# A change to a kernel

A Trainium2 kernel in raw Bass for eight cores. Each change is traced through the code before it is run; then its result is given, and at the end why.

## The inputs

From the reference program:

~~~python
kernel_name = 'mk_decoder_postln_d2_seqx_r8_97d042'
~~~

The reference program's inputs, by name, type and shape, before any split over the cores:

~~~text
x: float32 [32, 100, 256]
ctx_512: float32 [32, 1444, 64]
L0_attn_Wq: float32 [256, 256]
L0_attn_bq: float32 [256]
L0_attn_Wk: float32 [256, 256]
L0_attn_bk: float32 [256]
L0_attn_Wv: float32 [256, 256]
L0_attn_bv: float32 [256]
L0_attn_Wo: float32 [256, 256]
L0_attn_bo: float32 [256]
L0_xattn_Wq: float32 [256, 256]
L0_xattn_Wkv_expand: float32 [512, 64]
L0_xattn_Wout: float32 [256, 256]
L0_ffn_W1: float32 [1024, 256]
L0_ffn_W2: float32 [256, 1024]
L1_attn_w_norm: float32 [256]
L1_attn_w_qkv: float32 [384, 256]
L1_attn_w_out: float32 [256, 256]
L1_xattn_Wq: float32 [2048, 256]
L1_xattn_w_kc_q: float32 [16, 128, 192]
L1_xattn_w_kc_kv: float32 [16, 128, 64]
L1_xattn_W_qr: float32 [16, 192, 64]
L1_xattn_W_kr: float32 [16, 64, 64]
L1_xattn_Wo: float32 [256, 2048]
L1_ffn_w_gate: float32 [1024, 256]
L1_ffn_w_up: float32 [1024, 256]
L1_ffn_w_down: float32 [256, 1024]
~~~

## The kernel

This version passes the check below. Parts that the changes do not touch are left out, as marked.

~~~python
from contextlib import ExitStack
import numpy as np
import concourse.bass as bass
from concourse import mybir
F32 = mybir.dt.float32
F16 = mybir.dt.float16
BF16 = mybir.dt.bfloat16
ALU = mybir.AluOpType
ACT = mybir.ActivationFunctionType
AX = mybir.AxisListType
P = 128
CORES = 8
BY_BATCH = ("x", "ctx_512")
SLOTS = 4
HALF = SLOTS // 2
D = 256
DC = D // P
FF = 1024
FC = FF // P
LAT = 64
H0, HD0 = 16, 16
H1, KV1, HD1 = 32, 8, 8
HX, KX, QX, RX = 16, 128, 192, 64
QH = QX // 2
NKEY = 1444
NCH = 12
KP = -(-NKEY // NCH)
LASTK = NKEY - (KP - 1) * NCH
EPS = 1e-5
MAGIC = 12582912.0
QMAX, QMIN = 32767.0, -32768.0
ACT_SCALE = 0.1
PART1 = 4 * HD1
NEG = -1.0e30
HPB = 4
VROWS = P // HPB
SUM_ROW = HD0
NPIECE = 3
UH = 4
UNITS = HX // UH
PAIRS = NCH // 2
CPIECE = NCH // NPIECE
FRONT = (["xT0", "qk0", "v0", "kv_x0", "out_a0", "ln1", "xT1", "q_x0"]
         + [("x0", r, half) for r in range(H0 // HPB) for half in ("scores", "turn", "values")] + ["x0_pause", ("x0", H0 // HPB, "last")]
         + ["oT1", "out_x0", "ln2", "xT2", "hid_a", "hid_pause", "hid_b", "out_f0", "ln3", "normed", "quant_x",
            "quant_xT", "qkv1", "rope", "low1", "qT1", "kT1", "kT1_pause"]
         + [("a1", r, half) for r in range(H1 // HPB) for half in ("scores", "turn", "values")] + ["a1_pause", ("a1", H1 // HPB, "last")]
         + ["quant_o", "quant_oT", "out_a1"])
LAG = 1
LONG_LAG = 3
GROW = "hid_a"
SHRINK = "quant_xT"
STARTS = [t for t, stage in enumerate(FRONT) if not isinstance(stage, tuple) or stage[2] == "turn" or stage[1:] == (0, "scores")]
GROUPS = [FRONT[lo:hi] for lo, hi in zip(STARTS, STARTS[1:] + [len(FRONT)])]
def group_of(stage):
    return next(g for g, group in enumerate(GROUPS) if stage in group)
def lag_of(g):
    grown = max(0, g - group_of(GROW) + 1)
    shrunk = max(0, g - group_of(SHRINK) + 1)
    return max(LAG, min(LONG_LAG, LAG + grown) - shrunk)
def front_order():
    taken = 0
    for g in range(len(GROUPS)):
        for stage in GROUPS[g]:
            for j in range(HALF):
                yield stage, j
        while taken < g + 1 - lag_of(g):
            for stage in GROUPS[taken]:
                for j in range(HALF, SLOTS):
                    yield stage, j
            taken += 1
LATE = [stage for group in GROUPS[len(GROUPS) - LAG:] for stage in group]
def chunk_keys(c):
    return KP if c < LASTK else KP - 1
def chunk_at(c):
    return c * KP if c < LASTK else LASTK * KP + (c - LASTK) * (KP - 1)
def shape_constants(T):
    ident = np.eye(P, dtype=np.float32)
    causal = np.where(np.tril(np.ones((T, T), bool)), 0.0, NEG).astype(np.float32)
    def heads_of_rows(width):
        return (np.arange(P)[:, None] // width == np.arange(P // width)[None, :]).astype(np.float32)
    def picked(hd):
        picks = np.zeros((P, HPB, hd + 1), np.float32)
        for h in range(HPB):
            for d in range(hd):
                picks[h * VROWS + d, h, d] = 1.0
            picks[h * VROWS + SUM_ROW, h, hd] = 1.0
        return picks
# ... lines 89 to 91 left out
    cos1 = np.tile(np.concatenate([c, c], 1), (1, H1 + KV1)).astype(np.float32)
    sin1 = np.tile(np.concatenate([-s, s], 1), (1, H1 + KV1)).astype(np.float32)
# ... lines 94 to 101 left out
def decoder_kernel(nc, a):
    B, T, _ = a["x"].shape
    assert B == SLOTS and T <= P and HPB * T <= 512
    UQ = UH * T
    HU = UQ // 2
    with ExitStack() as ctx:
        def sb(name, shape, dt=F32):
            return ctx.enter_context(nc.sbuf_tensor(name, shape, dt))
        sems = {}
        def sem(name):
            if name not in sems:
                sems[name] = ctx.enter_context(nc.semaphore(name))
            return sems[name]
        ident = sb("ident_sb", [P, P])
        ident_b = sb("ident_b", [P, P], BF16)
        ident_h = sb("ident_h", [P, P], F16)
        ident_m = sb("ident_m", [P, P], F16)
        ones = sb("ones", [P, P])
        mhalf = sb("mhalf", [P, 1])
        eps = sb("eps", [P, 1])
# ... lines 122 to 142 left out
        NQKV = (H1 + 2 * KV1) * HD1
# ... lines 144 to 149 left out
        def per_slot(name, shape, dt=F32):
            return [sb(f"{name}{j}", shape, dt) for j in range(SLOTS)]
# ... lines 152 to 166 left out
        out_raw = per_slot("out_raw", [T, HPB * (HD0 + 1)])
        score_room = sb("scores", [P, SLOTS, HPB * T])
        scores = [score_room[0:T, j].rearrange("t (h k) -> t h k", h=HPB) for j in range(SLOTS)]
        rowmax = per_slot("rowmax", [T, HPB])
        rowsum = per_slot("rowsum", [T, HPB])
# ... lines 172 to 186 left out
        kblock1 = [b[:].bitcast(F16)[:, :, :, 0:T] for b in kblock]
        normed = attn
        x, y, xTx = xf, attn, xT
        xstat = per_slot("xstat", [T, 16])
# ... lines 191 to 214 left out
        def part(rows, *shape):
            n = int(np.prod(shape))
            at = used[0]
            used[0] += n
            views = [r[0:rows, at:at + n] for r in room]
            if len(shape) == 2:
                views = [w.rearrange("p (a b) -> p a b", a=shape[0]) for w in views]
            return views
# ... lines 223 to 229 left out
        qrkr = part(QH, 2, LAT)
        cqk = part(KX, LAT)
        psum = ctx.enter_context(nc.psum_tensor("psum", [P, 8, 512], F32))
        SCORE = (0, 1)
        ACC = 2
        WORK = (3, 4, 5, 6, 7)
        LATE_BANKS = (5, 6, 7)
        front_bank = [psum[:, b, :] for b in (0, 5, 6, 7)]
        PVC = HPB * T
        def group_keys(j):
            return rot[j][:, H1 * HD1:].rearrange("t (g d) -> t g d", g=KV1).unsqueeze(2)\
                .broadcast_to([T, KV1, H1 // KV1, HD1])
        block = ctx.enter_context(nc.Block())
        table_loads = [(rows0, a["rows0"]), (rows1, a["rows1"]), (picks0, a["picks0"]), (picks1, a["picks1"]), (causal, a["causal"])]
        a0_loads = [(b_a0, a["a0_biases"]), (w_a0_all, a["a0_weights"]), (bo, a["L0_attn_bo"])]
        a1_loads = [(w_qkv, a["L1_attn_w_qkv"].rearrange("(c p) e -> p c e", p=P)),
                    (w_out, a["L1_attn_w_out"].rearrange("(c p) e -> p c e", p=P))]
        x0_loads = [(w_x0kv, a["L0_xattn_Wkv_expand"]),
                    (w_x0q, a["L0_xattn_Wq"].rearrange("(c p) e -> p c e", p=P)),
                    (w_x0o, a["L0_xattn_Wout"].rearrange("(c p) e -> p c e", p=P))]
        f0_loads = [(w_f0a, a["L0_ffn_W1"].rearrange("(c p) e -> p c e", p=P)),
                    (w_f0b, a["L0_ffn_W2"].rearrange("(c p) e -> p c e", p=P))]
        rotary_loads = [(cosx, a["cosx"]), (sinx, a["sinx"]), (cos1, a["cos1"]), (sin1, a["sin1"]),
                        (w_norm, a["L1_attn_w_norm"].to_broadcast([T, D]))]
        late_loads = [(w_f1g[:], a["L1_ffn_w_gate"].rearrange("(c p) e -> p c e", p=P)),
                      (w_f1u, a["L1_ffn_w_up"].rearrange("(c p) e -> p c e", p=P)),
                      (w_f1d[:], a["L1_ffn_w_down"].rearrange("(c p) e -> p c e", p=P))]
        ROTATE_AT = [FRONT[FRONT.index(first) + n] for first in (("x0", H0 // HPB - 1, "turn"), ("a1", 0, "turn"))
                     for n in range(4)]
        ROTATE_STEPS = range(6, 30, 3)
        ROUND_AT = "hid_b"
        PREP_FROM = "ln3"
        PREP_TO = "out_a1"
        PREP_SLOTS = (1, 3)
        prep_points = [(stage, j) for stage, j in front_order() if j in PREP_SLOTS
                       and FRONT.index(PREP_FROM) <= FRONT.index(stage) < FRONT.index(PREP_TO)]
        PREPARE = {prep_points[n * len(prep_points) // (3 * HX)]: n for n in range(3 * HX)}
        assert len(PREPARE) == 3 * HX
        def half_sem(name, j):
            return sem(f"{name}_{'ab'[j // HALF]}")
        def need(eng, name, j, r=0, R=1):
            eng.wait_ge(sem(name), j * R + r + 1)
        step_count = {"vector_step": 0, "pool_step": 0}
        def after_step(eng, name):
            step_count[name] += 1
            eng.wait_ge(sem(name), step_count[name])
        def need_round(eng, name, j, r, R):
            eng.wait_ge(half_sem(name, j), r * HALF + j % HALF + 1)
        EARLY_KEYS = {(("a1", 2 * n, "values"), SLOTS - 1): n for n in range(NPIECE)}
        EARLY_BANKS = (2, 4)
        def early_bank(n):
            return psum[:, EARLY_BANKS[n % len(EARLY_BANKS)], :]
        NORMS = ("ln1", "ln2", "ln3", "ln4")
        XNORMS = ("ln5", "final")
        def need_nth(eng, name, j, tag, tags):
            if tags is XNORMS:
                eng.wait_ge(sem(name), norm_order.index((tag, j, 0)) + 1)
            else:
                eng.wait_ge(half_sem(name, j), tags.index(tag) * HALF + j % HALF + 1)
        def norm_sem(name, j):
            return sem(name) if name.startswith("xnorm") else half_sem(name, j)
        NU = SLOTS * UNITS
        NPAIR = NU * PAIRS
        SUM_OPS = PAIRS
        def added(g):
            U, p = divmod(g, PAIRS)
            return U * SUM_OPS + max(p, 1)
        EARLY_HEADS = HX // 2 // UNITS * (UNITS - 1)
        MAXIMA = UH // 2 * NPIECE
        MAX_AT = (0, 1, 3, 4, MAXIMA, MAXIMA, MAXIMA)
        def maxima_of(U, lo, hi):
            return [("max", U, k) for k in range(lo, hi)]
        FFN = [("gate", 0), ("up", 0), ("gate", 1), ("up", 1)]
        def between(U, p):
            uses = []
            j, u = divmod(U, UNITS)
            if U + 1 < NU:
                uses += [maxima_of(U + 1, k, k + 1) for k in range(MAX_AT[p], MAX_AT[p + 1])]
            if p == 3 and u == 0 and j > 0:
                uses.append([("out", j - 1, 0)])
            if u == 1 and j > 0 and p == 0:
                uses.append([("flip", j - 1, 0)])
            if u == 1 and 0 < j < SLOTS - 1 and 0 < p <= len(FFN):
                uses.append([(FFN[p - 1][0], j - 1, FFN[p - 1][1])])
            if u == 2 and 0 < j < SLOTS - 1 and p == 1:
                uses.append([("down", j - 1, 0)])
            if u == UNITS - 2 and 1 <= p <= NPIECE and j < SLOTS - 1:
                uses.append([("keys", j + 1, p - 1)])
            if p == 0 and u == UNITS - 2 and j + 1 < SLOTS:
                uses.append([("turn", j + 1, 0)])
            return uses
        def unit_items(g):
            U, p = divmod(g, PAIRS)
            j, u = divmod(U, UNITS)
            uses = between(U, p)
            chunks = [("chunk", n, 0) for n in (2 * g + 2, 2 * g + 3) if n < NU * NCH]
            late = [("out_begin", j, 0)] if g == NPAIR - 2 else []
            if g in ROTATE_STEPS:
# ... lines 328 to 330 left out
            if p < PAIRS - 1:
                first, second, rest = uses[0] if uses else [], uses[1] if len(uses) > 1 else [], \
                    [use for group in uses[2:] for use in group]
                items = chunks[:1] + first + chunks[1:] + second + pairs
                items += [("sums", U - 1, 0)] if p == 1 and U >= 1 else []
                items += rest + late
            else:
                items = [("row", U + 1, 0)] if U + 1 < NU else []
                items += [("query", U + 2, 0)] if U + 2 < NU else []
                items += pairs + chunks[:1] + [("context", U, 0)] + chunks[1:] + everything + late
            if j > 0 and (u, p) in NORM_AT and (j < SLOTS - 1 or u == 0):
                items.append((NORM_AT[u, p], j - 1, 0))
            return items
        NORM_AT = {(0, 3): "ln5", (0, 4): "ln5_end", (2, 1): "final", (2, 3): "final_end"}
        def opening():
            late = [("front", j, stage) for stage in LATE for j in range(HALF, SLOTS)]
            ends = [("front_end", j, 0) for j in range(SLOTS)]
            return ends[:1] + [("turn", 0, 0)] + late + [("query", 0, 0)] + ends[1:] \
                + maxima_of(0, 0, MAXIMA) + [("row", 0, 0), ("query", 1, 0)] \
                + [("chunk", 0, 0), ("chunk", 1, 0)]
        def tail():
            i, j = SLOTS - 2, SLOTS - 1
            return [("sums", NU - 1, 0), ("gate", i, 0), ("up", i, 0), ("out", j, 0), ("ln5", j, 0), ("gate", i, 1),
                    ("up", i, 1), ("ln5_end", j, 0), ("flip", j, 0), ("down", i, 0), ("gate", j, 0), ("final", i, 0),
                    ("up", j, 0), ("final_end", i, 0), ("gate", j, 1), ("up", j, 1), ("down", j, 0), ("final", j, 0),
                    ("final_end", j, 0)]
        ITEMS = opening() + [x for g in range(NPAIR) for x in unit_items(g)] + tail()
        norm_order = [item for item in ITEMS if item[0] in XNORMS]
        USES = ("keys", "query", "max", "row", "sums", "out", "flip", "gate", "up", "down", "turn")
        numbers = {x: n for n, x in enumerate(x for x in ITEMS if x[0] in USES and x[:2] != ("turn", 0))}
        BY_ACT = ("row", "turn", "flip")
        act_count = {x: n + 1 for n, x in enumerate(x for x in numbers if x[0] in BY_ACT)}
        dve_count = {x: n + 1 for n, x in enumerate(x for x in numbers if x[0] not in BY_ACT)}
        def released(eng, item):
            if item in act_count:
                eng.wait_ge(sem("act_read"), act_count[item])
            else:
                eng.wait_ge(sem("dve_read"), dve_count[item])
        switch = ITEMS.index(("front_end", SLOTS - 1, 0))
        before, last_in, bank_of, first_use = {}, {}, {}, {}
        held = None
        for at, item in enumerate(ITEMS):
            if item in numbers and item not in bank_of or item[0] == "out_begin":
                free = [b for b in WORK if b != held and (at > switch or b not in LATE_BANKS)]
                banks = [(b, b + 1) for b in free if b + 1 in free] if item[0] == "max" else [(b,) for b in free]
                banks = min(banks, key=lambda both: (max(last_in.get(b, (-1,))[0] for b in both), both))
# ... lines 377 to 383 left out
        def work_bank(item):
            banks = bank_of[item]
            return psum[:, banks[0]:banks[-1] + 1, :] if len(banks) > 1 else psum[:, banks[0], :]
        @block.sync
        def _(sp):
# ... lines 389 to 391 left out
            def load(pairs, name):
                for dst, src in pairs:
                    sp.dma_start(dst[:], src).then_inc(sem(name), 16)
            load(a0_loads, "a0_weights")
            load(table_loads, "tables")
            load(a1_loads, "a1_weights")
            load(x0_loads, "x0_weights")
            def load_head(h):
                i = h % 2
                if h >= 2:
                    sp.wait_ge(sem("head_weights_used"), h - 1)
                for dst, src in ((w128_h[i], a["head_w128"][h]), (w96_h[i], a["head_w96"][h]), (w64_h[i], a["head_w64"][h])):
                    sp.dma_start(dst, src).then_inc(sem(f"head_weights{i}"), 16)
            for h in range(2):
                load_head(h)
            load(f0_loads, "f0_weights")
            load(rotary_loads, "rotary")
            sp.wait_ge(sem("tables_set"), 1)
            full = (KP - 1) * NCH
            for j in range(SLOTS):
                sp.dma_start(ctx_tok[j][0:KP - 1, :, :], a["ctx_512"][j, 0:full, :].rearrange("(p c) d -> p c d", c=NCH))\
                    .then_inc(sem("ctx_in"), 16)
                sp.dma_start(ctx_tok[j][KP - 1:KP, 0:LASTK, :], a["ctx_512"][j, full:NKEY, :]
                             .rearrange("(p c) d -> p c d", c=LASTK)).then_inc(sem("ctx_in"), 16)
            for h in range(2, HX):
                load_head(h)
            for j in (HALF - 1, SLOTS - 1):
                need(sp, "out_f0", j)
            for dst, src in late_loads:
                sp.dma_start(dst, src).then_inc(sem("late_weights"), 16)
            for j in range(SLOTS):
                need(sp, "final", j)
                sp.dma_start(a["out"][j], y[j][:]).then_inc(sem("stored"), 16)
            sp.wait_ge(sem("stored"), 16 * B)
        @block.tensor
        def _(pe):
            def mm(out, lhsT, rhs, start=True, stop=True):
                return nc.tensor.matmul(out, lhsT, rhs, start=start, stop=stop)
            pe.wait_ge(sem("constants_set"), 1)
            pe.wait_ge(sem("x_in"), 48)
            def prepare_head(n):
                h, third = divmod(n, 3)
                i = h % 2
                at = h % 2 * LAT
                if third == 0:
                    pe.wait_ge(sem(f"head_weights{i}"), 16 * 3 * (h // 2 + 1))
                    if h >= 1:
                        pe.wait_ge(sem("head_stored"), h)
                    for c in range(2):
                        last = mm(psum[0:QH, 1, c * LAT:(c + 1) * LAT], qrT_h[i][:, c * QH:(c + 1) * QH], krT_h[i])
                    last.then_inc(sem("qrkr"), 1)
                elif third == 1:
                    mm(psum[at:at + LAT, 3, 0:D], kckv_h[i], woT_h[i])
                    pe.wait_ge(sem("qrkr_sb"), h + 1)
                    for c in range(2):
                        last = mm(psum[0:KX, 1, 2 * LAT:3 * LAT], kcqT_h[i][:, c, :], qrkr[i][:, c, :], c == 0, c == 1)
                    last.then_inc(sem("cqk"), 1)
                else:
                    pe.wait_ge(sem("cqk_sb"), h + 1)
                    for c in range(DC):
                        last = mm(psum[:, 3, D + c * LAT:D + (c + 1) * LAT], wq_h[i][:, c * P:(c + 1) * P], cqk[i])
                    last.then_inc(sem("head_weights_used"), 1)
            def flip(out, src, dtype=F32):
                for c in range(DC):
                    last = nc.tensor.transpose(out[:, c * T:(c + 1) * T], src[:, c * P:(c + 1) * P],
                                               (ident if dtype == F32 else ident_b)[0:T, 0:T])
                return last
            def project(out, lhsT, rhs, chunks):
                for c in range(chunks):
                    last = mm(out, lhsT[:, c, :], rhs[:, c, :], c == 0, c == chunks - 1)
                return last
            def feature_major(out, w, src, cols):
                for n, m in enumerate(cols):
                    for c in range(DC):
                        last = mm(out[:, n * T:(n + 1) * T], w[:, c, m * P:(m + 1) * P], src[:, c, :],
                                  c == 0, c == DC - 1)
                return last
            def attention_round(j, stage):
                tag, r, half = stage
                heads, groups, hd, picks = (H0, H0, HD0, picks0) if tag == "x0" else (H1, KV1, HD1, picks1)
                R = heads // HPB
                bank = front_bank[j]
                if half == "scores":
                    if r == 0:
                        need(pe, "x0_qT" if tag == "x0" else "kT1_sb", j)
# ... lines 477 to 479 left out
                    need_round(pe, tag + "_kblock", j, r, R)
                    mm(bank[0:T, 0:HPB * T], ident_b[0:T, 0:T], mask[:], True, False)
                    if tag == "x0":
                        last = mm(bank[0:T, 0:HPB * T], qT[j][:, r // (P // HD0 // HPB), :],
                                  kblock[j][:, r % 2, :, :], False, True)
                    else:
                        last = mm(bank[0:T, 0:HPB * T], qpartsT[j][:, r, :], kblock1[j][:, r % 2, :, :], False, True)
                    last.then_inc(half_sem(tag + "_scores", j), 1)
                elif half == "values":
# ... lines 489 to 491 left out
                    for h in range(HPB):
                        last = mm(bank[h * VROWS:(h + 1) * VROWS, PVC:PVC + T], vaug[j][:, (r * HPB + h) * groups // heads, :],
                                  probsT[j][:, h, :])
                    last.then_inc(half_sem(tag + "_values", j), 1)
                else:
                    if half == "turn":
                        need_round(pe, tag + "_shifted", j, r, R)
                        for h in range(HPB):
                            last = nc.tensor.transpose(bank[0:T, h * T:(h + 1) * T], scores[j][:, h, :],
                                                       ident[0:T, 0:T])
                    if r > 0:
                        need_round(pe, tag + "_outT", j, r - 1, R)
                        last = mm(bank[0:T, PVC:PVC + HPB * (hd + 1)], outT[j], picks[:].rearrange("p h d -> p (h d)"))
                    last.then_inc(half_sem(tag + "_turned", j), 1)
            def front(j, stage):
# ... lines 507 to 509 left out
                elif stage == "xT0":
                    mm(bank[0:LAT, DC * T:(DC + 1) * T], ctx_head[:, j, :], ident[0:T, 0:T])
                    flip(bank, xf[j]).then_inc(sem("xT0"), 1)
                elif stage == "qk0":
# ... lines 514 to 520 left out
                elif stage == "kv_x0":
                    need(pe, "phi_v", j, 1, 2)
                    pe.wait_ge(sem("x0_weights"), 16 * len(x0_loads))
                    for m in range(DC):
                        mm(bank[:, m * T:(m + 1) * T], w_x0kv[:, m * P:(m + 1) * P], ctx_headT[j][:])
                    mm(bank[0:T, DC * T:DC * T + D], ctx_headT[j][:], w_x0kv[:, D:2 * D]).then_inc(sem("kv_x0"), 1)
                elif stage == "out_a0":
                    need(pe, "context0", j)
                    need(pe, "x0_v", j)
                    mm(bank[0:T, 0:D], ones[0:1, 0:T], bo[0:1, :], True, False)
                    for c in range(DC):
                        last = mm(bank[0:T, 0:D], kv0[j][:, c, :], w_a0["Wo"][:, c, :], False, c == DC - 1)
                    last.then_inc(sem("out_a0"), 1)
                elif stage == "xT1":
# ... lines 535 to 557 left out
                elif stage == "out_f0":
                    need(pe, "gelu", j)
                    project(bank[0:T, 0:D], hid[j], w_f0b, FC).then_inc(sem("out_f0"), 1)
                elif stage == "quant_xT":
                    need(pe, "quant_x", j)
                    flip(bank.bitcast(BF16), quant[j], BF16).then_inc(sem("quant_xT"), 1)
                elif stage == "qkv1":
                    need(pe, "quant_xT_sb", j)
                    project(bank[0:T, 0:NQKV], quantT[j], w_qkv_i, DC).then_inc(sem("qkv1"), 1)
                elif stage in ("qT1", "kT1"):
                    need(pe, "low1", j)
                    if stage == "kT1":
                        need(pe, "qT1_sb", j)
                    src = (qparts if stage == "qT1" else kparts)[j][:].rearrange("t h s d -> t (h s d)")
                    for r in range(H1 // HPB):
                        last = nc.tensor.transpose(bank.bitcast(F16)[:, r * T:(r + 1) * T],
                                                   src[:, r * P:(r + 1) * P], ident_h[0:T, 0:T])
                    last.then_inc(sem(stage), 1)
                elif stage == "quant_oT":
                    need(pe, "quant_o", j)
                    flip(bank.bitcast(BF16), quant[j], BF16).then_inc(sem("quant_oT"), 1)
                elif stage == "out_a1":
                    need(pe, "quant_oT_sb", j)
                    project(bank[0:T, 0:D], quantT[j], w_out_i, DC).then_inc(sem("out_a1"), 1)
            def project_heads(out, j, first, end):
                pe.wait_ge(sem("unit_out"), j * UNITS + end * UNITS // (HX // 2))
                for h in range(first, end):
                    last = mm(out[0:T, 0:D], ctxn[h // UH][:, h % UH * T:(h % UH + 1) * T], out_w[:, h, :],
                              h == 0, h == HX // 2 - 1)
                return last
            def turn_keys(out, j, k):
                for c in range(k * CPIECE, (k + 1) * CPIECE):
                    K, at = chunk_keys(c), chunk_at(c) - chunk_at(k * CPIECE)
                    last = nc.tensor.transpose(out[0:LAT, at:at + K], key[j][0:K, c, :], ident[0:K, 0:K])
                return last
            def early_keys(k):
                need(pe, "keys_rotated", 0)
                if k >= len(EARLY_BANKS):
                    pe.wait_ge(sem("early_low"), k - len(EARLY_BANKS) + 1)
                turn_keys(early_bank(k), 0, k).then_inc(sem("early_keys"), 1)
            def take(item):
                for last in before[item]:
                    released(pe, last)
                if any(b in LATE_BANKS for b in first_use[item]):
                    need(pe, "ln4", SLOTS - 1)
                return work_bank(item)
            def score_chunk(n):
                U, c = divmod(n, NCH)
                j = U // UNITS
                if c == 0:
                    need(pe, "key_ones", j)
                    pe.wait_ge(sem("q_again"), U + 1)
                    released(pe, ("row", U, 0))
                if n >= len(SCORE):
                    pe.wait_ge(sem("chunk_exp"), n - len(SCORE) + 1)
                K, at = chunk_keys(c), chunk_at(c)
                out = psum[0:K, SCORE[n % len(SCORE)], 0:UQ]
                mm(out, keyT_hi[j][:, at:at + K], q_hl[U % 2][:], True, False)
                mm(out, keyT_lo[j][:, at:at + K], q_hm[U % 2][:], False, True).then_inc(sem("chunk_scores"), 1)
            def value_pair(g):
                U, p = divmod(g, PAIRS)
                pe.wait_ge(sem("chunk_exp"), (2 * g + 2))
                if p == 0 and U >= 1:
                    pe.wait_ge(sem("context_copied"), U)
                for s in range(2):
                    c = 2 * p + s
                    K = chunk_keys(c)
                    for half in range(2):
                        last = mm(psum[half * LAT:(half + 1) * LAT, ACC, 0:HU], key[U // UNITS][0:K, c, :],
                                  prob[g % 4][0:K, s, half * HU:(half + 1) * HU], c == 0, c == NCH - 1)
                last.then_inc(sem("pairs_used"), 1)
            def walk(items):
                for item in items:
                    what, i, k = item
                    if item == ("out", SLOTS - 1, 0):
                        out = work_bank(item)
                    elif item in numbers:
                        out = take(item)
                    if what == "front":
                        front(i, k)
                    elif what == "out_begin":
                        project_heads(take(("out", i, 0)), i, 0, EARLY_HEADS)
                    elif what == "chunk":
                        score_chunk(i)
                    elif what == "pair":
                        value_pair(i)
                    elif what == "turn":
                        need(pe, "ln4", i)
                        if i == 0:
                            flip(front_bank[0], x[i]).then_inc(sem("xT4"), 1)
                        else:
                            flip(out, x[i]).then_inc(sem("work_ready"), 1)
                    elif what == "keys":
                        need(pe, "keys_rotated", i)
                        turn_keys(out, i, k).then_inc(sem("work_ready"), 1)
                    elif what == "query":
                        j, u = divmod(i, UNITS)
                        if u < 2 and j == 0:
                            need(pe, "xT4_sb", j)
                        elif u < 2:
                            released(pe, ("turn", j, 0))
                        for pair in range(UH // 2):
                            h = u * UH + 2 * pair
                            for c in range(DC):
                                last = mm(out[:, pair * T:(pair + 1) * T],
                                          score_w[:, c, h:h + 2, :].rearrange("p h l -> p (h l)"),
                                          xTx[j][:, c, :], c == 0, c == DC - 1)
                        last.then_inc(sem("work_ready"), 1)
                    elif what == "max":
                        j = i // UNITS
                        if k == 0:
                            released(pe, ("query", i, 0))
                        heads, piece = k // NPIECE, k % NPIECE
                        lo, hi = chunk_at(piece * CPIECE), chunk_at((piece + 1) * CPIECE)
                        for s in range(2):
                            h = 2 * heads + s
                            last = mm(out[0:T, s, 0:hi - lo], q_hl[i % 2][:, h * T:(h + 1) * T], keyT_hi[j][:, lo:hi])
                        last.then_inc(sem("work_ready"), 1)
                    elif what == "row":
                        pe.wait_ge(sem("umax"), (i + 1))
                        for h in range(UH):
                            last = mm(out[LAT:LAT + 1, h * T:(h + 1) * T], umax[:, h:h + 1], ident_m[0:T, 0:T])
                        last.then_inc(sem("work_ready"), 1)
                    elif what == "sums":
                        if i < NU - 1:
                            pe.wait_ge(sem("prob_sum"), (i + 1) * SUM_OPS)
                            parts = [ptotal]
                        else:
                            pe.wait_ge(sem("prob_sum"), i * SUM_OPS + PAIRS - 2)
                            pe.wait_ge(sem("chunk_exp"), 2 * NPAIR)
                            parts = [psums[:, 0], psums[:, 1], prob[(NPAIR - 1) % 4][:, 0], prob[(NPAIR - 1) % 4][:, 1]]
                        for n, part_of in enumerate(parts):
                            K = KP if n < 2 else chunk_keys(NCH - 1)
                            for half in range(2):
                                last = mm(out[half * LAT:(half + 1) * LAT, 0:HU], ones[0:K, 0:LAT],
                                          part_of[0:K, half * HU:(half + 1) * HU], n == 0, n == len(parts) - 1)
                        last.then_inc(sem("work_ready"), 1)
                    elif what == "out":
                        project_heads(out, i, EARLY_HEADS if i == SLOTS - 1 else 0, HX // 2).then_inc(sem("work_ready"), 1)
                    elif what == "flip":
                        need(pe, "ln5", i)
                        flip(out, y[i]).then_inc(sem("work_ready"), 1)
                    elif what in ("gate", "up"):
                        released(pe, ("flip", i, 0))
                        pe.wait_ge(sem("late_weights"), 16 * len(late_loads))
                        feature_major(out, w_f1g if what == "gate" else w_f1u, xTf, range(k * HPB, (k + 1) * HPB))\
                            .then_inc(sem("work_ready"), 1)
                    elif what == "down":
                        for c in range(FC):
                            if c % HPB == 0:
                                released(pe, ("up", i, c // HPB))
                            last = mm(out[0:T, 0:D], fhid[:, c // HPB, c % HPB * T:(c % HPB + 1) * T], w_f1d[:, c, :],
                                      c == 0, c == FC - 1)
                        last.then_inc(sem("work_ready"), 1)
            for stage, j in front_order():
                if (stage, j) == (ROUND_AT, 0):
                    pe.wait_ge(sem("wabs"), 1)
                    mm(psum[:, 3, 0:2], ones[:], wstat[:, 0:2]).then_inc(sem("wabs_sum"), 1)
                front(j, stage)
                if (stage, j) in PREPARE:
                    prepare_head(PREPARE[stage, j])
                if (stage, j) in EARLY_KEYS:
                    early_keys(EARLY_KEYS[stage, j])
            pe.wait_ge(sem("head_stored"), HX)
            walk(ITEMS)
        @block.scalar
        def _(act):
            def run(out, in_, func=ACT.Copy, **kw):
                return nc.scalar.activation(out, in_, func, **kw)
            def measure_weights():
                act.wait_ge(sem("a1_weights"), 16 * len(a1_loads))
                run(wtmp, w_qkv[:], ACT.Abs, accum_out=wstat[:, 0:1]).then_inc(sem("wabs_qkv"), 1)
                act.wait_ge(sem("wabs_qkv"), 1)
                run(wtmp[:, :, 0:D], w_out[:], ACT.Abs, accum_out=wstat[:, 1:2]).then_inc(sem("wabs"), 1)
            def prepare_head(n):
                h, third = divmod(n, 3)
                i = h % 2
                at = h % 2 * LAT
                if third == 0:
                    act.wait_ge(sem("qrkr"), h + 1)
                    run(qrkr[i].rearrange("p c d -> p (c d)"), psum[0:QH, 1, 0:2 * LAT]).then_inc(sem("qrkr_sb"), 1)
                elif third == 1:
                    act.wait_ge(sem("cqk"), h + 1)
                    run(cqk[i], psum[:, 1, 2 * LAT:3 * LAT]).then_inc(sem("cqk_sb"), 1)
                else:
                    if h == 0:
                        act.wait_ge(sem("wround"), 6)
                    act.wait_ge(sem("head_weights_used"), h + 1)
                    run(out_w[at:at + LAT, h // UH * 2 + h % UH // 2, :], psum[at:at + LAT, 3, 0:D])
                    run(score_w[:, :, h, :], psum[:, 3, D:D + DC * LAT].rearrange("p (c d) -> p c d", c=DC))\
                        .then_inc(sem("head_stored"), 1)
            def two(src):
                return src[:, 0:DC * T].rearrange("p (c t) -> p c t", c=DC)
            def front(j, stage):
                bank = front_bank[j]
                if isinstance(stage, tuple):
                    tag, r, half = stage
                    R, hd = (H0 // HPB, HD0) if tag == "x0" else (H1 // HPB, HD1)
                    if half == "values":
                        need_round(act, tag + "_values", j, r, R)
                        run(outT[j], bank[:, PVC:PVC + T]).then_inc(half_sem(tag + "_outT", j), 1)
                    elif half != "scores":
                        need_round(act, tag + "_turned", j, r, R + 1)
                        if half == "turn":
# ... lines 762 to 790 left out
                elif stage == "hid_b":
                    if j % 2 == 1:
                        for i in (j - 1, j):
                            need(act, "grid", i)
                            run(hid[i][:], hid[i][:], ACT.Gelu_apprx_tanh).then_inc(sem("gelu"), 1)
                elif stage == "normed":
                    need(act, "ln3", j)
                    run(normed[j][:], xf[j][:], ACT.Square, accum_out=stat[j][:, 10:11]).then_inc(sem("squares"), 1)
                elif stage in ("quant_xT", "quant_oT"):
                    need(act, stage, j)
                    run(quantT[j][:], two(bank.bitcast(BF16))).then_inc(sem(stage + "_sb"), 1)
                elif stage == "rope":
                    need(act, "rotated", j)
                    q = rot[j][:, 0:H1 * HD1].rearrange("t (h d) -> t h d", d=HD1)
# ... lines 805 to 808 left out
                    last.then_inc(sem("high1"), 1)
                elif stage == "qT1":
                    need(act, "qT1", j)
                    run(qpartsT[j][:], bank.bitcast(F16)[:, 0:H1 // HPB * T].rearrange("p (r t) -> p r t", t=T))\
                        .then_inc(sem("qT1_sb"), 1)
            def copy_keys(j, k, w):
                lo, hi = chunk_at(k * CPIECE), chunk_at((k + 1) * CPIECE)
                run(keyT_hi[j][0:LAT, lo:hi], w[0:LAT, 0:hi - lo])
                run(keyT_hi[j][LAT:P, lo:hi], w[0:LAT, 0:hi - lo]).then_inc(sem("key_again"), 1)
            def early_keys(k):
                need(act, "a1_v", 0)
                act.wait_ge(sem("early_keys"), k + 1)
                copy_keys(0, k, early_bank(k))
            def exp_chunk(n):
                g, s = divmod(n, 2)
                act.wait_ge(sem("chunk_scores"), (n + 1))
                if g >= 4:
                    act.wait_ge(sem("pairs_used"), (g - 3))
                    act.wait_ge(sem("prob_sum"), added(g - 4))
                K = chunk_keys(n % NCH)
                run(prob[g % 4][0:K, s, :], psum[0:K, SCORE[n % len(SCORE)], 0:UQ], ACT.Exp).then_inc(sem("chunk_exp"), 1)
            def walk(items):
                for item in items:
                    what, i, k = item
                    if what == "front":
                        front(i, k)
                    elif what == "chunk":
                        exp_chunk(i)
                    elif what == "context":
                        act.wait_ge(sem("pairs_used"), (i + 1) * PAIRS)
                        u = i % UNITS
                        run(ctxn[u // 2][:, u % 2 * HU:(u % 2 + 1) * HU], psum[:, ACC, 0:HU]).then_inc(sem("context_copied"), 1)
                    elif item == ("turn", 0, 0):
                        act.wait_ge(sem("xT4"), 1)
                        run(xTx[0][:], two(front_bank[0])).then_inc(sem("xT4_sb"), 1)
                    elif what in ("turn", "keys", "query", "flip", "gate", "row"):
                        act.wait_ge(sem("work_ready"), numbers[item] + 1)
                        w = work_bank(item)
                        if what == "turn":
                            run(xTx[i][:], two(w)).then_inc(sem("act_read"), 1)
                        elif what == "row":
                            run(q_hm[i % 2][LAT:LAT + 1, :], w[LAT:LAT + 1, 0:UQ]).then_inc(sem("act_read"), 1)
                        elif what == "keys":
# ... lines 852 to 871 left out
        def _(dve):
            V = nc.vector
            dve.wait_ge(sem("x_in"), 48)
            dve.wait_ge(sem("tables"), 16 * len(table_loads))
            V.tensor_copy(ident_b[:], ident[:])
            V.tensor_copy(ident_h[:], ident[:])
            V.tensor_scalar(ident_m[:], ident[:], -1.0, None, ALU.mult)
            V.tensor_copy(mask[:], causal[:].unsqueeze(1).broadcast_to([T, HPB, T])).then_inc(sem("tables_made"), 1)
            def round_weights():
                dve.wait_ge(sem("wabs_sum"), 1)
                V.tensor_scalar(wstat[:, 2:3], psum[:, 3, 0:1], 1.0 / (D * NQKV), EPS, ALU.mult, ALU.max)
                V.tensor_scalar(wstat[:, 3:4], psum[:, 3, 1:2], 1.0 / (D * D), EPS, ALU.mult, ALU.max)\
                    .then_inc(sem("wscale"), 1)
                dve.wait_ge(sem("wscale"), 1)
# ... lines 886 to 897 left out
            def variance(j, tag, tags, name, t, st):
                V.bn_stats(st[:, 0:6], t[:]).then_inc(sem("vector_step"), 1)
                after_step(dve, "vector_step")
                V.bn_aggr(st[:, 6:8], st[:, 0:6]).then_inc(norm_sem(name + "_var", j), 1)
            def normalise(j, tag, tags, name, out, t, st):
                need_nth(dve, name + "_rstd", j, tag, tags)
                V.tensor_scalar(out[:], t[:], st[:, 6:7], st[:, 9:10], ALU.subtract, ALU.mult).then_inc(sem(tag), 1)
            def residual(j, ready, tag):
                need(dve, ready, j)
                V.tensor_tensor(xf[j][:], front_bank[j][0:T, 0:D], xf[j][:], ALU.add).then_inc(sem("vector_step"), 1)
                after_step(dve, "vector_step")
                variance(j, tag, NORMS, "norm", xf[j], stat[j])
            def attention_round(j, stage):
                tag, r, half = stage
                heads, hd = (H0, HD0) if tag == "x0" else (H1, HD1)
                R = heads // HPB
                bank = front_bank[j]
                raw = bank[0:T, 0:HPB * T].rearrange("p (h t) -> p h t", h=HPB)
                if half == "scores":
                    need_round(dve, tag + "_scores", j, r, R)
                    V.tensor_reduce(rowmax[j][:], raw, AX.X, ALU.max).then_inc(sem("vector_step"), 1)
                    after_step(dve, "vector_step")
                    V.tensor_tensor(scores[j][:], raw, rowmax[j][:].unsqueeze(2).broadcast_to([T, HPB, T]),
                                    ALU.subtract).then_inc(half_sem(tag + "_shifted", j), 1)
                elif half != "turn" and r > 0:
                    need_round(dve, tag + "_kept", j, r - 1, R)
                    sums = out_raw[j][:, 0:HPB * (hd + 1)].rearrange("p (h d) -> p h d", h=HPB)
# ... lines 925 to 950 left out
            def front(j, stage):
# ... lines 952 to 958 left out
                elif stage == "v0":
# ... lines 960 to 966 left out
                    for c in range(DC):
                        last = V.tensor_tensor_scan(expq[j][:, 0, c, :], ones[:, 0:T], kv0[j][:, c, :], 0.0,
                                                    ALU.mult, ALU.add)
                    last.then_inc(sem("vector_step"), 1)
# ... lines 971 to 978 left out
                elif stage == "out_f0":
                    residual(j, "out_f0", "ln3")
                elif stage in ("ln1", "ln2", "ln3"):
                    normalise(j, stage, NORMS, "norm", xf[j], xf[j], stat[j])
                elif stage in ("hid_a", "hid_b"):
# ... lines 984 to 988 left out
                    if half:
# ... lines 990 to 993 left out
                        V.tensor_scalar(hid[j][:], hid[j][:], MAGIC, ACT_SCALE, ALU.subtract, ALU.mult)\
                            .then_inc(sem("grid"), 1)
                elif stage == "quant_x":
                    need(dve, "rms", j)
                    dve.wait_ge(sem("rotary"), 16 * len(rotary_loads))
                    scaled = V.scalar_tensor_tensor(out=normed[j][:], in0=xf[j][:], scalar=stat[j][:, 13:14],
                                                    in1=w_norm[:], op0=ALU.mult, op1=ALU.mult)
                    if j % HALF == HALF - 1:
                        scaled.then_inc(sem("vector_step"), 1)
                        after_step(dve, "vector_step")
                        quantise((j - 1, j), normed, 6, "quant_x")
                elif stage == "qkv1":
                    need(dve, "qkv1", j)
                    V.tensor_scalar(qkv[j][:], bank[0:T, 0:NQKV], stat[j][:, 11:12], None, ALU.mult)\
                        .then_inc(sem("qkv1_sb"), 1)
                elif stage == "rope":
                    need(dve, "rot_sin", j)
                    n = (H1 + KV1) * HD1
                    V.tensor_tensor(qkv[j][:, 0:n], qkv[j][:, 0:n], cos1[:], ALU.mult).then_inc(sem("vector_step"), 1)
                    after_step(dve, "vector_step")
                    V.tensor_tensor(rot[j][:], rot[j][:], qkv[j][:, 0:n], ALU.add).then_inc(sem("rotated"), 1)
                elif stage == "low1":
                    need(dve, "high1", j)
                    q = rot[j][:, 0:H1 * HD1].rearrange("t (h d) -> t h d", d=HD1)
                    V.tensor_tensor(qparts[j][:, :, 1, :], q, qparts[j][:, :, 0, :], ALU.subtract)
                    V.tensor_tensor(kparts[j][:, :, 2, :].rearrange("t (g r) d -> t g r d", g=KV1), group_keys(j),
                                    kparts[j][:, :, 0, :].rearrange("t (g r) d -> t g r d", g=KV1), ALU.subtract)\
                        .then_inc(sem("low1"), 1)
                elif stage == "kT1":
                    need(dve, "kT1", j)
                    V.tensor_copy(kpartsT[j][:], bank.bitcast(F16)[:, 0:H1 // HPB * T].rearrange("p (r t) -> p r t", t=T))\
                        .then_inc(sem("kT1_sb"), 1)
                elif stage == "quant_o":
                    if j % HALF == HALF - 1:
                        need_round(dve, "a1_attn", j, H1 // HPB - 1, H1 // HPB)
# ... lines 1029 to 1035 left out
            def ones_row(j):
                V.memset(keyT_lo[j][LAT:LAT + 1, :], 1.0).then_inc(sem("key_ones"), 1)
            def lower_keys(j, k, w):
                dve.wait_ge(sem("key_again"), j * NPIECE + k + 1)
                lo, hi = chunk_at(k * CPIECE), chunk_at((k + 1) * CPIECE)
                return V.tensor_tensor(keyT_lo[j][0:LAT, lo:hi], w[0:LAT, 0:hi - lo], keyT_hi[j][0:LAT, lo:hi],
                                       ALU.subtract)
# ... lines 1043 to 1116 left out
        def _(pool):
            G = nc.gpsimd
# ... lines 1119 to 1128 left out
            def root(j, tag, tags, name, st):
                need_nth(pool, name + "_var", j, tag, tags)
                G.tensor_tensor(st[:, 8:9], st[:, 7:8], eps[0:T, :], ALU.add).then_inc(sem("pool_step"), 1)
                after_step(pool, "pool_step")
                G.tensor_tensor(st[:, 9:10], st[:, 8:9], mhalf[0:T, :], ALU.pow).then_inc(norm_sem(name + "_rstd", j), 1)
            def block_keys(j, tag, r):
                heads, rows, blocks, keysT = (H0, rows0, kblock, kT0) if tag == "x0" else (H1, rows1, kblock1, kpartsT)
                per = rows.shape[1] // HPB
                if r >= 2:
                    need_round(pool, tag + "_scores", j, r - 2, heads // HPB)
                at = r % per * HPB
                G.tensor_tensor(blocks[j][:, r % 2, :, :],
                                keysT[j][:, r // per:r // per + 1, :].broadcast_to([P, HPB, T]),
                                rows[:, at:at + HPB].unsqueeze(2).broadcast_to([P, HPB, T]), ALU.mult)\
                    .then_inc(half_sem(tag + "_kblock", j), 1)
            def front(j, stage):
                if isinstance(stage, tuple):
                    tag, r, half = stage
                    if half == "scores" and r + 1 < (H0 if tag == "x0" else H1) // HPB:
                        block_keys(j, tag, r + 1)
                elif stage == "kv_x0":
                    need(pool, "kT0", j)
                    block_keys(j, "x0", 0)
                elif stage in ("out_a0", "out_x0", "out_f0", "out_a1"):
                    tag = {"out_a0": "ln1", "out_x0": "ln2", "out_f0": "ln3", "out_a1": "ln4"}[stage]
                    root(j, tag, NORMS, "norm", stat[j])
                elif stage == "normed":
                    need(pool, "squares", j)
                    G.tensor_tensor(stat[j][:, 12:13], stat[j][:, 10:11], per_d[0:T, :], ALU.mult)\
                        .then_inc(sem("pool_step"), 1)
                    after_step(pool, "pool_step")
                    G.tensor_tensor(stat[j][:, 14:15], stat[j][:, 12:13], eps[0:T, :], ALU.add)\
                        .then_inc(sem("pool_step"), 1)
                    after_step(pool, "pool_step")
                    G.tensor_tensor(stat[j][:, 13:14], stat[j][:, 14:15], mhalf[0:T, :], ALU.pow)\
                        .then_inc(sem("rms"), 1)
                elif stage == "qkv1":
                    need(pool, "qkv1_sb", j)
                    n = (H1 + KV1) * HD1
                    q3 = qkv[j][:, 0:n].rearrange("t (h d) -> t h d", d=HD1)
                    r3 = rot[j][:].rearrange("t (h d) -> t h d", d=HD1)
                    s3 = sin1[:].rearrange("t (h d) -> t h d", d=HD1)
                    half = HD1 // 2
                    G.tensor_tensor(r3[:, :, 0:half], q3[:, :, half:HD1], s3[:, :, 0:half], ALU.mult)
                    G.tensor_tensor(r3[:, :, half:HD1], q3[:, :, 0:half], s3[:, :, half:HD1], ALU.mult)\
                        .then_inc(sem("rot_sin"), 1)
                    G.tensor_copy(vaug[j][:, 0:KV1, 0:HD1], qkv[j][:, n:].rearrange("t (g d) -> t g d", g=KV1))\
                        .then_inc(sem("a1_v"), 1)
                elif stage == "kT1":
                    need(pool, "kT1_sb", j)
                    block_keys(j, "a1", 0)
# ... lines 1180 to 1198 left out
            def add_probabilities(g):
# ... lines 1200 to 1205 left out
                K = chunk_keys(2 * p)
# ... lines 1207 to 1215 left out
            def walk(items):
                for item in items:
                    what, i, k = item
                    if what == "front":
                        front(i, k)
                    elif what == "rotate":
                        rotate_keys(*pieces[k])
                    elif what == "pair":
                        add_probabilities(i)
                    elif what in ("ln5", "final"):
                        root(i, what, XNORMS, "xnorm", xstat[i])
# ... lines 1227 to 1232 left out
def kernel(**inputs):
# ... lines 1234 to 1236 left out
    T = v["x"].shape[1]
# ... lines 1238 to 1255 left out
    for name, arr in v.items():
# ... lines 1257 to 1260 left out
        args[name] = nc.dram_tensor(f"in_{name}", shape, mybir.dt.from_np(arr.dtype), kind="ExternalInput").ap()
    per_core = v["x"].shape[0] // CORES
    args["out"] = nc.dram_tensor("out_x", (per_core,) + v["x"].shape[1:], F32, kind="ExternalOutput").ap()
# ... lines 1264 to 1269 left out
~~~

## The check

Each version is built for the chip and then run in the instruction-level simulator with its race detector on. The run must end, and the outputs must be finite and agree with the reference within bounds. A version can fail by a data race, a semaphore race, a deadlock, NaN or inf, wrong values, a read of memory that it has not written, or a refusal by the build. The simulator fills memory that was never written with NaN and refuses most reads of bytes that still belong to an earlier tile. The race detector takes semaphore waits and drains, with what follows from them, as order. Queue order serves between TensorE's matmuls and transposes, except in the row-tile case below; on another engine it does not order a compute instruction's write after an earlier compute instruction's read, whatever the distance. It also counts as data races, when nothing orders them, two engines on one PSUM bank and 32-partition quadrant, reads included; two matmuls from different row tiles of one tiling mode into one bank and quadrant; and two Pool instructions in which different Q7 cores both read or both write the same 16 partitions, the cores being counted from each operand's start partition. A wait on an engine's compute instruction covers its earlier compute instructions. Most reads of SBUF or PSUM bytes last written under another tensor's name are refused, padding included.

## Change 1, to the kernel above

~~~diff
--- before.py
+++ after.py
@@ -275,8 +275,11 @@
             eng.wait_ge(sem(name), step_count[name])
         def need_round(eng, name, j, r, R):
             eng.wait_ge(half_sem(name, j), r * HALF + j % HALF + 1)
+        FILL = {"ln3": 1, "normed": 2, "quant_x": 3, "quant_xT": 1, "qkv1": 1, "rope": 2, "low1": 2, "qT1": 1, "kT1": 1,
+                "kT1_pause": 3, ("a1", 0, "scores"): 2, ("a1", 1, "scores"): 2, "quant_o": 3, "out_a1": 2}
+        FILL_TURN, FILL_QUERY, FILL_MAX, FILL_ROW, FILL_CHUNK = 4, 4, 2, 4, 4
         EARLY_KEYS = {(("a1", 2 * n, "values"), SLOTS - 1): n for n in range(NPIECE)}
-        EARLY_BANKS = (2, 4)
+        EARLY_BANKS = (4,)
         def early_bank(n):
             return psum[:, EARLY_BANKS[n % len(EARLY_BANKS)], :]
         NORMS = ("ln1", "ln2", "ln3", "ln4")
@@ -429,6 +432,10 @@
                 return nc.tensor.matmul(out, lhsT, rhs, start=start, stop=stop)
             pe.wait_ge(sem("constants_set"), 1)
             pe.wait_ge(sem("x_in"), 48)
+            filler = ones[:].bitcast(BF16)
+            def fill(n):
+                for _ in range(2 * n):
+                    mm(psum[:, ACC, 0:2 * P], ident_b[:], filler)
             def prepare_head(n):
                 h, third = divmod(n, 3)
                 i = h % 2
@@ -633,8 +640,13 @@
                         out = work_bank(item)
                     elif item in numbers:
                         out = take(item)
+                    if what == "row" and i == 0:
+                        fill(FILL_ROW)
+                    if what == "chunk" and i == 0:
+                        fill(FILL_CHUNK)
                     if what == "front":
                         front(i, k)
+                        fill(FILL.get(k, 0))
                     elif what == "out_begin":
                         project_heads(take(("out", i, 0)), i, 0, EARLY_HEADS)
                     elif what == "chunk":
@@ -645,6 +657,7 @@
                         need(pe, "ln4", i)
                         if i == 0:
                             flip(front_bank[0], x[i]).then_inc(sem("xT4"), 1)
+                            fill(FILL_TURN)
                         else:
                             flip(out, x[i]).then_inc(sem("work_ready"), 1)
                     elif what == "keys":
@@ -663,6 +676,8 @@
                                           score_w[:, c, h:h + 2, :].rearrange("p h l -> p (h l)"),
                                           xTx[j][:, c, :], c == 0, c == DC - 1)
                         last.then_inc(sem("work_ready"), 1)
+                        if i == 0:
+                            fill(FILL_QUERY)
                     elif what == "max":
                         j = i // UNITS
                         if k == 0:
@@ -673,6 +688,8 @@
                             h = 2 * heads + s
                             last = mm(out[0:T, s, 0:hi - lo], q_hl[i % 2][:, h * T:(h + 1) * T], keyT_hi[j][:, lo:hi])
                         last.then_inc(sem("work_ready"), 1)
+                        if i == 0:
+                            fill(FILL_MAX)
                     elif what == "row":
                         pe.wait_ge(sem("umax"), (i + 1))
                         for h in range(UH):
@@ -714,6 +731,7 @@
                     pe.wait_ge(sem("wabs"), 1)
                     mm(psum[:, 3, 0:2], ones[:], wstat[:, 0:2]).then_inc(sem("wabs_sum"), 1)
                 front(j, stage)
+                fill(FILL.get(stage, 0))
                 if (stage, j) in PREPARE:
                     prepare_head(PREPARE[stage, j])
                 if (stage, j) in EARLY_KEYS:
~~~

### Trace

1. The diff in order.
   - New tables `FILL` (stage to count) and `FILL_TURN`, `FILL_QUERY`, `FILL_MAX`, `FILL_ROW`, `FILL_CHUNK`; plain Python integers.
   - `EARLY_BANKS` goes from (2, 4) to (4,): PSUM banks of the early key pieces, and the wait on `early_low`.
   - `filler = ones[:].bitcast(BF16)` and `fill(n)`: 2n matmuls of `ident_b` and `filler` into bank ACC = 2, columns 0:256.
   - In PE `walk`: fills before row 0 and chunk 0, and after each late front, turn 0, query 0 and each max of unit 0.
   - In the PE `front_order` loop: a fill after each `front(j, stage)`.
   No semaphore is added.

2. Operand legality. `ones` is F32 [128, 128], so the bitcast gives [128, 256] in BF16. `ident_b` is BF16 [128, 128]. The product is [128, 256] in fp32, 1 KiB per partition, inside one 2 KiB bank. The Trainium skill's PSUM page limits a matmul output to one bank of 512 fp32 columns, so 256 fits. Both operands start at partition 0 and both are 16-bit. The value 1.0 in F32 reads as the BF16 pair 0.0 and 1.0, so the results are finite. Legal.

3. Who writes the operands before the first fill? The first nonzero entry is "ln3", count 1, so two matmuls follow `front(0, "ln3")`. PE opens with `pe.wait_ge(sem("constants_set"), 1)` and has already read `ones` in "out_a0" (`ones[0:1, 0:T]`). `ident_b` is written by `V.tensor_copy(ident_b[:], ident[:])` at the start of the DVE queue. Before ln3, PE passed `need_round(pe, tag + "_shifted", ...)` in the x0 turns, a wait on a later DVE instruction, and that covers the earlier copy. No printed line rewrites either tensor. Closed for uninitialised reads and for a SBUF race.

4. Does another engine touch bank 2 while fills run? The passing version used it for early pieces 0 and 2 (n % 2 == 0). With one entry, `n % 1` is 0 and every piece goes to bank 4. ACT uses the shared `early_bank(k)` function, so it moves too; the DVE caller is left out. Other printed users before the walk are: `front_bank` in banks 0, 5, 6, 7; `prepare_head` in 1 and 3; the weight sums in bank 3. The left-out front lines have `bank` available, but their bodies cannot be read. In the printed code bank 2 belongs to PE alone until "context".

5. Do fills reach past the first value pair, whose sums would be overwritten? Walk fills are keyed as follows.
   - "front": only from `opening()`. `STARTS` makes every non-tuple stage its own group and LAG is 1, so LATE is ["out_a1"] and the items are slots 2 and 3; `FILL.get("out_a1")` gives 2, four matmuls each.
   - "turn" with i == 0, "query" with i == 0, "max" with i == 0: `("max", U, k)` carries the unit as i, so these are the six maxima of unit 0, all in `maxima_of(0, 0, MAXIMA)`.
   - "row" with i == 0 and "chunk" with i == 0: both in `opening()`, and chunk 0 is number n = 0 only.
   `between(U, p)` adds maxima of U + 1 only, so unit 0 never returns there. `unit_items` adds row U + 1, query U + 2 and chunks from 2. Value pairs appear only in `unit_items`, after the opening. So every fill precedes pair 0.

6. Stale fill data or bits in bank 2. Pair 0 has c = 0 and `start` true for both halves: partitions 0-63 and 64-127, columns 0:HU. By the Trainium skill's PSUM page, a first matmul clears the bits of the bank over the quadrants written and overwrites, so the sum starts clean. With HU at most 256, the ACT read `psum[:, ACC, 0:HU]` sees only columns the pairs wrote. TensorE to TensorE order is queue order; K is 121 or 120 for pairs and 128 for the fill, all from partition 0, so the rows used are one full-height tile and not distinct row tiles. ACT's first read waits for `pairs_used` at PAIRS = 6, after the fills in the same PE queue. Closed.

7. Bank 4 reuse between early pieces. PE now waits for k >= 1: `early_low` at 1 for piece 1 and at 2 for piece 2. Piece 0 is written after ("a1", 0, "values") slot 3, piece 1 after ("a1", 2, ...), piece 2 after ("a1", 4, ...). The bank's readers are ACT's two copies in `copy_keys` and DVE's `lower_keys`, which first waits `key_again` at j*3 + k + 1, here k + 1. ACT's increment sits on its second copy and covers the first. If the left-out DVE early routine increments `early_low` on `lower_keys`, the wait covers both readers. The old rule needed the same from piece 0 when piece 2 reused bank 2. No race follows from the printed lines.

8. Could the tighter wait deadlock? Piece 1 at round 2 needs DVE's lowering of piece 0. That needs ACT's copy of piece 0, which needs `a1_v` of slot 0 (Pool at qkv1, long past) and `early_keys` at 1, already issued. ACT and DVE only need to reach their early points for piece 0 before demanding something PE issues after piece 1. The shared table `EARLY_KEYS` puts those points at round 0, two rounds earlier. The exact DVE placement is left out; with the shared table, no cycle forms.

9. First walk use of bank 4, which is now held last by piece 2 instead of piece 1. The first item to take a work bank is query 0; before `switch` only 3 and 4 are free, with equal history, so bank 3. Any bank-4 user comes after turn 0, where PE does `need(pe, "ln4", i)`. That increment is on a DVE normalise that follows the front rounds, since LATE holds only out_a1 and all three early points lie in the front loop. With the DVE early routine at those points, the wait covers the lowering of piece 2 and, through `key_again`, ACT's copies. This holds for piece 2 as for piece 1.

10. Do the fills disturb neighbours? `front(j, stage)` attaches its increment to its own last matmul before `fill`, and `last` inside query 0 and each max of unit 0 is incremented before the fill. Fills carry no increment. In "turn", the fill follows `.then_inc(sem("xT4"), 1)`. The fill before row 0 comes after `take(item)` and adds nothing to the wait on `umax`. No signal is moved.

11. Weighing. The added matmuls write only bank 2, emptied of early keys, and end before pair 0 overwrites it. The riskiest new access is the repeated writing of bank 4 by early pieces 1 and 2; `pe.wait_ge(sem("early_low"), k - len(EARLY_BANKS) + 1)` closes it, with the residual doubt on DVE's left-out placement. The forecast is a pass.

Verdict before the run: it passes the check (chance of passing: 88 in 100).

### Result

The version passed the check. It also gave the right result on a Trainium2 chip.

## Why change 1 passed

A near version failed with a data race:

~~~text
PsumBankConflict: PSUM bank conflict (core 0): Activation READ(psum) and the earlier PE WRITE(psum) both use PSUM bank 1, partitions 0-31, and nothing orders them: the earlier instruction is PE instruction #387 and engine Activation is only synchronized with PE instructions through #379.
Prior Instruction I-712 :  PE Matmult out=[dt.float32@psum_set+768:[[4096, 128], [1, 256]]] in=[dt.bfloat16@ones_set:[[256, 128], [1, 256]], dt.bfloat16@ident_b_set:[[128, 128], [1, 128]]] start_tensor_calc=True stop_tensor_calc=True tile_size=(128, 128) tile_position=(0, 0) 
[cut]
~~~

From that version to this one:

~~~diff
--- before.py
+++ after.py
@@ -280,5 +280,5 @@
         FILL_TURN, FILL_QUERY, FILL_MAX, FILL_ROW, FILL_CHUNK = 4, 4, 2, 4, 4
         EARLY_KEYS = {(("a1", 2 * n, "values"), SLOTS - 1): n for n in range(NPIECE)}
-        EARLY_BANKS = (2, 4)
+        EARLY_BANKS = (4,)
         def early_bank(n):
             return psum[:, EARLY_BANKS[n % len(EARLY_BANKS)], :]
@@ -436,5 +436,5 @@
             def fill(n):
                 for _ in range(2 * n):
-                    mm(psum[:, 1, 2 * P:4 * P], ident_b[:], filler)
+                    mm(psum[:, ACC, 0:2 * P], ident_b[:], filler)
             def prepare_head(n):
                 h, third = divmod(n, 3)
~~~

The rule comes from the check and the message: two engines on one PSUM bank and 32-partition quadrant need an order, even at disjoint columns. The fills carry no increment of their own, so another engine that uses the fill bank has to be ordered with them in some other way, for example by a wait on a later TensorE compute instruction, which covers them.

`mm(psum[:, ACC, 0:2 * P], ident_b[:], filler)` puts them in bank 2. In the printed code its other users are the value pairs and the copy under "context", which waits for `pairs_used` at `(i + 1) * PAIRS`. Every fill precedes pair 0 in the TensorE queue, and pair 0 starts with `c == 0`. `EARLY_BANKS = (4,)` removes the early keys, which ACT reads.

The near version aimed at `psum[:, 1, 2 * P:4 * P]`. The message's PE write at `psum_set+768` is bank 1 from column 256. ACT reads bank 1 in `prepare_head`, likely `run(qrkr[i]...)` or `run(cqk[i], ...)`, ordered only through PE instruction #379 while the fill is #387. The columns do not overlap; the bank does.

Had the fills moved to bank 2 with (2, 4) kept, piece 0 would sit there when the ("a1", 1, "scores") fills of slots 2 and 3 are issued, before any wait on `early_low` (not run).

The trace in hindsight. The forecast was right. Steps 4 to 6 decided it: bank 2 is cleared of early keys, every fill precedes pair 0, and `context` waits for `pairs_used`. Step 4 names `prepare_head` in banks 1 and 3, likely the bank-1 user that the near version hit.

Step 5 is false in "every non-tuple stage its own group": the groups of `x0_pause` and `a1_pause` also hold the "last" tuple that follows. LATE is still `["out_a1"]`.

Steps 7, 8 and 9 rest on the left-out DVE early routine, ACT's early placement and the `ln4` normalise; step 3 on the left-out write of `ones`. The pass settles these doubts for the checker, and the chip gave the right result.

To carry over. When filler matmuls without increments are added, check that every other engine using their PSUM bank, at any column, is ordered with them, and move earlier tenants of that bank elsewhere where no wait orders their readers before the fills.
